# Softmax denominators shared between ScalarE and VectorE, with SBUF scratch merged to make room

A Trainium2 kernel in raw Bass, reviewed for correctness before it was run.

## The reference

~~~python
import numpy as np
import jax
import jax.numpy as jnp
def _softmax(x, axis=-1):
    return jax.nn.softmax(x, axis=axis)
def _gelu(x):
    return jax.nn.gelu(x, approximate=True)
def _silu(x):
    return jax.nn.silu(x)
def _sigmoid(x):
    return jax.nn.sigmoid(x)
def _layernorm(x, axis=-1, eps=1e-05):
    m = jnp.mean(x, axis=axis, keepdims=True)
    v = jnp.var(x, axis=axis, keepdims=True)
    return (x - m) / jnp.sqrt(v + eps)
def _scatter_add(tgt, idx, src, axis=0):
    return tgt.at[idx].add(src)
def _segment_sum(src, seg, n):
    return jax.ops.segment_sum(src, seg, n)
kernel_name = 'mk_seq_preln_d1_jaxref_r4_d279df'
def setup_inputs(seed: int=0):
    np.random.seed(seed)
    _w = jnp.asarray
    def _L0_attn_setup():
        import jax, jax.numpy as jnp
        import numpy as np
        N_HEADS = 16
        def _rope_tables(C, d_head):
            i = jnp.arange(d_head // 2, dtype=jnp.float32)
            theta = jnp.power(10000.0, -2.0 * (i - 1.0) / d_head)
            ang = jnp.arange(C, dtype=jnp.float32)[:, None] * theta[None, :]
            return (jnp.cos(ang), jnp.sin(ang))
        def _rotate(t, cos, sin):
            te, to = (t[..., 0::2], t[..., 1::2])
            re = te * cos - to * sin
            ro = te * sin + to * cos
            return jnp.stack([re, ro], axis=-1).reshape(t.shape)
        key = jax.random.key(seed)
        k1, k2, k3 = jax.random.split(key, 3)
        B, C, D = (2, 512, 256)
        x = jax.random.normal(k1, (B, C, D), dtype=jnp.float32)
        Wqkv = jax.random.normal(k2, (D, 3 * D), dtype=jnp.float32) * 0.02
        Wout = jax.random.normal(k3, (D, D), dtype=jnp.float32) * 0.02
        bout = jnp.zeros((D,), dtype=jnp.float32)
        return {'x': x, 'Wqkv': Wqkv, 'Wout': Wout, 'bout': bout}
    _L0_attn_in = _L0_attn_setup()
    def _L0_ffn_setup():
        import jax, jax.numpy as jnp
        import numpy as np
        D_MODEL = 256
        EXPERT_DIM = 128
        N_EXPERTS = 8
        TOP_K = 2
        def _sq_relu(h):
            return jnp.square(jax.nn.relu(h))
        key = jax.random.key(seed)
        ks = jax.random.split(key, 6)
        s = 0.02
        x = jax.random.normal(ks[0], (2, 512, D_MODEL), dtype=jnp.float32)
        Ws1 = jax.random.normal(ks[1], (D_MODEL, EXPERT_DIM), dtype=jnp.float32) * s
        Ws2 = jax.random.normal(ks[2], (EXPERT_DIM, D_MODEL), dtype=jnp.float32) * s
        W1 = jax.random.normal(ks[3], (N_EXPERTS, D_MODEL, EXPERT_DIM), dtype=jnp.float32) * s
        W2 = jax.random.normal(ks[4], (N_EXPERTS, EXPERT_DIM, D_MODEL), dtype=jnp.float32) * s
        Wr = jax.random.normal(ks[5], (D_MODEL, N_EXPERTS), dtype=jnp.float32) * s
        return {'x': x, 'Ws1': Ws1, 'Ws2': Ws2, 'W1': W1, 'W2': W2, 'Wr': Wr}
    _L0_ffn_in = _L0_ffn_setup()
    _d = {'L0_attn_x': _L0_attn_in['x'], 'L0_attn_Wqkv': _L0_attn_in['Wqkv'], 'L0_attn_Wout': _L0_attn_in['Wout'], 'L0_attn_bout': _L0_attn_in['bout'], 'L0_ffn_Ws1': _L0_ffn_in['Ws1'], 'L0_ffn_Ws2': _L0_ffn_in['Ws2'], 'L0_ffn_W1': _L0_ffn_in['W1'], 'L0_ffn_W2': _L0_ffn_in['W2'], 'L0_ffn_Wr': _L0_ffn_in['Wr']}
    _x0 = _d['L0_attn_x']
    _d['L0_attn_x'] = jax.random.normal(jax.random.fold_in(jax.random.key(seed), 1), (8, 1024, 256), dtype=_x0.dtype)
    del _x0
    return _d
def reference(L0_attn_x, L0_attn_Wqkv, L0_attn_Wout, L0_attn_bout, L0_ffn_Ws1, L0_ffn_Ws2, L0_ffn_W1, L0_ffn_W2, L0_ffn_Wr):
    def _L0_attn_ref(x, Wqkv, Wout, bout):
        import jax, jax.numpy as jnp
        import numpy as np
        N_HEADS = 16
        def _rope_tables(C, d_head):
            i = jnp.arange(d_head // 2, dtype=jnp.float32)
            theta = jnp.power(10000.0, -2.0 * (i - 1.0) / d_head)
            ang = jnp.arange(C, dtype=jnp.float32)[:, None] * theta[None, :]
            return (jnp.cos(ang), jnp.sin(ang))
        def _rotate(t, cos, sin):
            te, to = (t[..., 0::2], t[..., 1::2])
            re = te * cos - to * sin
            ro = te * sin + to * cos
            return jnp.stack([re, ro], axis=-1).reshape(t.shape)
        B, C, D = x.shape
        H = N_HEADS
        dh = D // H
        qkv = x @ Wqkv
        q, k, v = jnp.split(qkv, 3, axis=-1)
        q = q.reshape(B, C, H, dh).transpose(0, 2, 1, 3)
        k = k.reshape(B, C, H, dh).transpose(0, 2, 1, 3)
        v = v.reshape(B, C, H, dh).transpose(0, 2, 1, 3)
        cos, sin = _rope_tables(C, dh)
        q_rot = _rotate(q, cos, sin)
        k_rot = _rotate(k, cos, sin)
        scale = 1.0 / jnp.sqrt(jnp.asarray(dh, dtype=x.dtype))
        num = jnp.exp(jnp.einsum('bhqd,bhkd->bhqk', q_rot, k_rot) * scale)
        den = jnp.sum(jnp.exp(jnp.einsum('bhqd,bhkd->bhqk', q, k) * scale), axis=-1, keepdims=True)
        attn = num / den
        causal = jnp.tril(jnp.ones((C, C), dtype=bool))
        attn = jnp.where(causal[None, None], attn, 0.0)
        y = jnp.einsum('bhqk,bhkd->bhqd', attn, v)
        y = y.transpose(0, 2, 1, 3).reshape(B, C, D)
        return y @ Wout + bout
    def _L0_ffn_ref(x, Ws1, Ws2, W1, W2, Wr):
        import jax, jax.numpy as jnp
        import numpy as np
        D_MODEL = 256
        EXPERT_DIM = 128
        N_EXPERTS = 8
        TOP_K = 2
        def _sq_relu(h):
            return jnp.square(jax.nn.relu(h))
        shape = x.shape
        xf = x.reshape(-1, D_MODEL)
        out_shared = _sq_relu(xf @ Ws1) @ Ws2
        logits = xf @ Wr
        top_vals, top_idx = jax.lax.top_k(logits, TOP_K)
        rw = jax.nn.softmax(top_vals.astype(jnp.float32), axis=-1).astype(x.dtype)
        onehot = jax.nn.one_hot(top_idx, N_EXPERTS, dtype=x.dtype)
        prob = jnp.einsum('tk,tke->te', rw, onehot)
        prob = jnp.trunc(prob)
        h = _sq_relu(jnp.einsum('td,edf->tef', xf, W1))
        y = jnp.einsum('tef,efd->ted', h, W2)
        out_routed = jnp.einsum('ted,te->td', y, prob)
        return (out_shared + out_routed).reshape(shape)
    x = L0_attn_x
    x = x + _L0_attn_ref(_layernorm(x, axis=-1), L0_attn_Wqkv, L0_attn_Wout, L0_attn_bout)
    x = x + _L0_ffn_ref(_layernorm(x, axis=-1), L0_ffn_Ws1, L0_ffn_Ws2, L0_ffn_W1, L0_ffn_W2, L0_ffn_Wr)
    return x
_drawn_inputs = setup_inputs
def setup_inputs(seed=0):
    import zlib
    import numpy as np
    out = dict(_drawn_inputs(seed))
    spreads = {'L0_attn_bout': (0.0, 0.1)}
    factors = {}
    for name, (base, spread) in spreads.items():
        noise = np.random.default_rng([zlib.crc32(name.encode()), seed]).standard_normal(out[name].shape)
        drawn = base * np.exp(spread * noise) if base else spread * noise
        out[name] = jnp.asarray(drawn.astype(out[name].dtype))
    for name, factor in factors.items():
        out[name] = (out[name] * factor).astype(out[name].dtype)
    return out
~~~

## The kernel before

This version passed the check below.

Parts that the change does not touch are left out, as marked.

~~~python
import concourse.bass as bass
from concourse import mybir
from contextlib import ExitStack
import numpy as np
F32 = mybir.dt.float32
BF16 = mybir.dt.bfloat16
I32 = mybir.dt.int32
ALU = mybir.AluOpType
ACT = mybir.ActivationFunctionType
AXIS_X = mybir.AxisListType.X
B, C, D = 8, 1024, 256
H, DH = 16, 16
HG = 4
G = H // HG
P = 128
NB = C // P
KC = D // P
E, F = 8, 128
HALF = C // 2
PARTS, TERMS = 3, 6
ROWS = TERMS * DH
EPS = 1e-5
SCALE = 1.0 / DH ** 0.5
RING = 3
Q_TERMS = (0, 0, 0, 1, 1, 2)
K_TERMS = (0, 1, 2, 0, 1, 0)
FILLS = 2 * TERMS
CHUNKS = [
# ... lines 29 to 34 left out
DIAGONALS = {2: [(0, 2, 512), (640, 1, 0)], 3: [(0, 2, 512), (768, 1, 0)], 4: [(0, 2, 384)]}
MASKS = {c: len(d) * HG for c, d in DIAGONALS.items()}
MASKS_UNIT = sum(MASKS.values())
ORDER = [5, (0,), 4, (1,), 3, (2,), 7, (3,), 6, (4,), 7]
ORDER_FIRST = [16, (0,), 1, (1,), 1, (2,), 1, (3,), 1, (4,), 12]
ORDER_LAST = [0, (0,), 4, (1,), 0, (2,), 7, (3,), 11, (4,), 10]
def unit_steps(order, dens):
    steps, dens = [], list(dens)
    for item in order:
        if isinstance(item, tuple):
            steps += [("num", item[0], j) for j in (range(HG) if item[0] < 4 else range(0, HG, 2))]
        else:
            steps += [dens.pop(0) for _ in range(item)]
    return steps
STEPS = [unit_steps(ORDER, [("den", j, i) for j in range(HG) for i in range(NB)])] * G
STEPS.append(unit_steps(ORDER_LAST, [("den", j, i) for half in (1, 0) for j in range(HG)
                                     for i in range(half * NB // 2, (half + 1) * NB // 2)]))
STEPS.append(unit_steps(ORDER_FIRST, [("den", j, i) for j in range(HG) for i in range(NB)]))
NSTEP = len(STEPS[0])
LAST_STEP = [{c: max(s for s, x in enumerate(steps) if x[:2] == ("num", c)) for c in range(5)} for steps in STEPS]
FIRST_DEN = [next(s for s, x in enumerate(steps) if x[0] == "den") for steps in STEPS]
FIRST_NUM = [next(s for s, x in enumerate(steps) if x[0] == "num") for steps in STEPS]
LAST_HIGH_DEN = max(s for s, x in enumerate(STEPS[G]) if x[0] == "den" and x[2] >= NB // 2)
def unit_of(b, g):
    return G if b == B - 1 and g == G - 1 else G + 1 if b == 0 and g == 0 else g
PIECES = [(0, 0), (0, 1), (1, 0), (1, 1), (2, 0), (2, 1), (2, 2), (3, 1), (3, 0), (3, 2), (4, 0), (4, 1)]
PV_STEPS = [
    (15, 17, 25, 27, 33, 35, 37, 40, 42, 43, 45, 48),
    (11, 20, 24, 26, 28, 34, 37, 38, 43, 45, 48, 49),
    (11, 20, 23, 27, 29, 33, 35, 37, 41, 43, 45, 48),
    (13, 15, 19, 26, 30, 33, 39, 41, 46, 47, 48, 49),
    (6, 9, 20, 21, 25, 29, 30, 31, 35, 44, 46, 48),
    (21, 23, 26, 28, 31, 33, 35, 38, 40, 42, 45, 47),
]
PV_AT = [dict(zip(steps, PIECES)) for steps in PV_STEPS]
CHUNK_END = [(0, 1), (1, 1), (2, 2), (3, 2), (4, 1)]
Y_FIRST, Y_LAST = [(0, 0), (3, 0)], [(3, 1), (4, 1)]
TAKE_Y = [47, 42, 37, 42, 36, 39]
LOW_LAG = 3
RECIPROCALS = (32, 25, 16, 25)
SIDE = [
    {0: ("v", 0), 4: ("qk", 0), 8: ("v", 1), 12: ("v", 2), 14: ("turn", 1), 20: ("qk", 2), 28: ("turn", 3),
     30: ("v", 3), 35: ("norm", 0), 38: ("norm", 1)},
    {0: ("qk", 0), 3: ("acc", 0), 5: ("turn", 1), 7: ("qk", 2), 15: ("acc", 1), 17: ("acc", 2),
     21: ("turn", 3), 22: ("acc", 3), 30: ("t2", 0), 33: ("t2", 1), 34: ("t2", 2), 38: ("t2", 3),
     40: ("route", 0), 44: ("ffn", 0), 47: ("route", 1)},
    {0: ("qk", 0), 5: ("ffn", 1), 7: ("route", 2), 8: ("turn", 1), 13: ("qk", 2), 17: ("ffn", 2),
     22: ("norm", 0), 23: ("turn", 3), 26: ("ffn", 3), 29: ("norm", 1), 32: ("acc", 0), 36: ("acc", 1),
     39: ("acc", 2), 46: ("xt", 0), 48: ("xt", 1)},
    {0: ("acc", 3), 1: ("xt", 2), 6: ("xt", 3), 8: ("qk", 0), 12: ("ffn", 4), 14: ("turn", 1), 20: ("ffn", 5),
     23: ("qk", 2), 28: ("turn", 3), 35: ("ffn", 6), 38: ("ffn", 7)},
    {0: ("acc", 3), 2: ("ffn", 4), 5: ("ffn", 5), 9: ("ffn", 6), 17: ("ffn", 7), 37: ("end", 0),
     38: ("end", 1), 40: ("end", 2), 47: ("end", 3), 49: ("end", 4)},
    {0: ("qk", 0), 4: ("v", 0), 8: ("turn", 1), 10: ("v", 1), 14: ("qk", 2), 18: ("v", 2), 22: ("turn", 3), 24: ("v", 3)},
]
IN_TWO = {("v", 0), ("v", 1), ("v", 2), ("v", 3), ("qk", 0), ("qk", 2)}
FFN = [("up", 0), ("up", 1), ("down", 0), ("up", 2), ("down", 1), ("up", 3), ("down", 2), ("down", 3)]
PAIR_OF = (1, 1, 0, 0)
END_TILES = [("norm", 0), ("acc", 2), ("acc", 3), ("t2", 2), ("t2", 3), ("norm", 1), ("up", 2),
             ("logits_t", 1), ("acc", 0), ("acc", 1), ("up", 3), ("down", 2), ("t2", 0), ("t2", 1),
             ("logits", 1), ("down", 3), ("logits_t", 0), ("up", 0), ("up", 1), ("logits", 0), ("down", 0),
             ("down", 1), ("routed", 0)]
IN_LOOP = sum(kind == "end" for kind, _ in SIDE[G].values())
RECIPROCALS_LAST = (5, 35)
BRANCH_LAST = 28
TILES = {"v": 4, "xt": 4, "qk": 2 * G, "norm": 4, "acc": 8, "t2": 4, "route": 3, "ffn": 8, "gen": 12 * E}
STATS2 = (1, 29)
STATS1 = {(1, 49): 0, (2, 4): 1, (2, 11): 2, (2, 15): 3, (2, 45): 4}
COPY = (1, 43)
GAP = (1, 49)
BRANCH = (3, 42)
def branch_step(b, g):
    return BRANCH_LAST if unit_of(b, g) == G else BRANCH[1] if g == BRANCH[0] else None
def runs(kind, g, first, last):
    if first and (kind in ("t2", "route", "ffn") or kind in ("norm", "acc") and PAIR_OF[g] == 1):
        return False
    if last and g == G - 1:
        return True
    return not (last and (kind == "xt" or kind in ("qk", "turn") and g == G - 1))
def block(nc, x, w_qkv, w_out, b_out, ws1, ws2, w1, w2, wr, cos_in, sin_in, out):
    x_v = x.rearrange("b (n p) d -> b p n d", p=P)
    out_v = out.rearrange("b (n p) d -> b p n d", p=P)
    scratch = nc.dram_tensor("qk_parts", (2, PARTS, 2, DH * HG, C), BF16, kind="Internal").ap()
    with ExitStack() as ctx:
        def sb(name, shape, dt=F32):
            return ctx.enter_context(nc.sbuf_tensor(name, shape, dt))
        def ps(name, shape):
            return ctx.enter_context(nc.psum_tensor(name, shape, F32))
        def sem(name):
            return ctx.enter_context(nc.semaphore(name))
        stack = sb("stack", [P, 2, 2, 2, HG * C], BF16)
        probs = sb("probs", [P, 2, HG, C])
        x_in = sb("x_in", [P, NB, D])
        xn = sb("xn", [P, 2, 2, D])
        xnt = sb("xnt", [P, KC, C])
        v_sb = sb("v_sb", [P, NB, H, 2, DH])
        x_acc = sb("x_acc", [P, NB, D])
        x_mid = sb("x_mid", [P, NB, D])
        y_sb = sb("y_sb", [P, 2, C])
        w_qk = sb("w_qk", [P, KC, G, P])
        w_v = sb("w_v", [P, KC, D])
        w_o = sb("w_o", [P, 2, D])
        ws1_sb = sb("ws1_sb", [P, KC, F])
        ws2_sb = sb("ws2_sb", [P, D])
        wr_sb = sb("wr_sb", [P, KC, 32])
        cos_sb = sb("cos_sb", [P, C])
        sin_sb = sb("sin_sb", [P, C])
        bias = sb("bias", [P, D])
        ident = sb("ident", [P, P])
        ones = sb("ones", [P, P])
        parts = sb("parts", [P, 2, PARTS, HALF], BF16)
        rest = sb("rest", [P, HALF])
        raw = sb("raw", [P, HALF])
        rot = sb("rot", [P, HALF])
        turned = sb("turned", [P, HALF])
        den = sb("den", [P, 2, NB, HG])
        rden = sb("rden", [P, NB, 2, HG])
        spread = [xn[:, t, :, :].rearrange("p i d -> p (i d)") for t in range(2)]
        stats = sb("stats", [P, NB, 6])
        mean_var = sb("mean_var", [P, 2, NB, 2])
        rstd = sb("rstd", [P, 2, NB])
        root = [sb(f"root{i}", [P, NB]) for i in range(3)]
        xn2t = sb("xn2t", [P, KC, C])
        hidden = sb("hidden", [P, 2 * P])
        hidden2 = sb("hidden2", [P, 2, 2 * P])
        logits_t = sb("logits_t", [P, 2 * P])
        logits = sb("logits", [P, NB, E])
        top = sb("top", [P, NB, 8])
        gap = sb("gap", [P, NB])
        gap_exp = sb("gap_exp", [P, NB])
        weight = sb("weight", [P, NB])
        prob = sb("prob", [P, NB, E])
        routed = sb("routed", [1, 1])
        routed_i = sb("routed_i", [1, 1], I32)
        gate = sb("gate", [P, 2 * P])
        w1_now = sb("w1_now", [P, KC, F])
        w2_now = sb("w2_now", [P, D])
        scores = ps("scores", [P, RING, 2 * HALF])
        y_ps = ps("y_ps", [P, HALF])
        side = ps("side", [P, HALF])[:, :]
        loaded = sem("loaded")
        tables_loaded = sem("tables_loaded")
        more_loaded = sem("more_loaded")
        consts = sem("consts")
        weights_ready = sem("weights_ready")
        x_first = sem("x_first")
# ... lines 181 to 186 left out
        rot_sent = sem("rot_sent")
        plain_stacked = [sem("plain_stacked0"), sem("plain_stacked1")]
        rot_stacked = [sem("rot_stacked0"), sem("rot_stacked1")]
        out_sent = sem("out_sent")
        out_again = sem("out_again")
        scores_ready = sem("scores_ready")
        exp_done = sem("exp_done")
        masked = sem("masked")
        chunk_used = sem("chunk_used")
        y_ready = sem("y_ready")
        y_taken = sem("y_taken")
        spread_ready = sem("spread_ready")
        den_used = sem("den_used")
        full = {k: sem(f"{k}_full") for k in TILES}
        taken = {k: sem(f"{k}_taken") for k in TILES}
        xn_ready = sem("xn_ready")
        xn2_ready = sem("xn2_ready")
        raw_ready = sem("raw_ready")
        middle_ready = sem("middle_ready")
# ... lines 206 to 209 left out
        gap_exped = sem("gap_exped")
        weight_ready = sem("weight_ready")
        hidden_ready = sem("hidden_ready")
        routed_ready = sem("routed_ready")
        expert_loaded = sem("expert_loaded")
        gate_ready = sem("gate_ready")
        out_ready = sem("out_ready")
        end_full = sem("end_full")
        end_taken = sem("end_taken")
        raw_of = [raw[:, :], y_sb[:, 0, 0:HALF]]
        rot_of = [rot[:, :], y_sb[:, 0, HALF:C]]
        rest_of = [rest[:, :], y_sb[:, 1, 0:HALF]]
        turned_of = [turned[:, :], y_sb[:, 1, HALF:C]]
        PARTNER = [p ^ HG for p in range(32)]
        program = ctx.enter_context(nc.Block())
        MORE_LOADS = 13
        held = {e: sem(f"held_{e}") for e in ("sp", "pool", "pe", "dve")}
        def at1(b, per, k):
            return b * per + k + 1
        def score_tile(n):
            return scores[:, n % RING, :]
        def bank(n):
            n %= 2 * RING
            return scores[:, n // 2, n % 2 * HALF:(n % 2 + 1) * HALF]
        def at(b, per, k):
            return b * per + k
        stage = probs[:, 0, 0, 0:KC * 2 * D].rearrange("p (k n) -> p k n", k=KC)
        def first_fill(engine, a, term, heads, stacked):
            part = (Q_TERMS, K_TERMS)[a][term]
            src = scratch[0].rearrange("c s (d h) t -> c s d (h t)", h=HG)
            cols = slice(heads * HG // 2 * C, (heads + 1) * HG // 2 * C)
            engine.dma_start(stack[term:ROWS:TERMS, 0, 0, a, cols], src[part, a][:, cols]).then_inc(stacked, 16)
        @program.sync
        def _(sp):
# ... lines 244 to 258 left out
            def send_parts(b, g):
                parity = g % 2
                for half in range(2):
                    for kind, sent, stacked in ((0, plain_sent, plain_stacked), (1, rot_sent, rot_stacked)):
# ... lines 263 to 267 left out
                        sp.dma_start(scratch[kind, :, :, :, half * HALF:(half + 1) * HALF].rearrange("c s r t -> (s r) c t"),
                                     parts[:, kind, :, :]).then_inc(sent, 16)
                        if half == 1:
                            if kind == 0 and not (isinstance(b, int) and b == 0 and g < 2):
                                sp.wait_ge(scores_ready, at(b, G * NSTEP, (g - 1) * NSTEP))
                                sp.sem_inc(held["sp"], 1)
                            fill_stacks(b, g, kind, sent, stacked)
            def fill_stacks(b, g, kind, sent, stacked):
# ... lines 276 to 279 left out
                for a, terms in enumerate((Q_TERMS, K_TERMS)):
                    for term, part in enumerate(terms):
                        sp.dma_start(stack[term:ROWS:TERMS, parity, kind, a, :], src[part, a]).then_inc(stacked[parity], 16)
            def batch(b, first, last):
                for g in range(G):
# ... lines 285 to 301 left out
            def first_parts(kind, half, sent):
                sp.dma_start(scratch[kind, :, :, :, half * HALF:(half + 1) * HALF].rearrange("c s r t -> (s r) c t"),
                             parts[:, half, :, :]).then_inc(sent, 16)
            sp.sem_inc(out_sent, 1)
            for half in range(2):
# ... lines 307 to 329 left out
        def _(pool):
            nc.gpsimd.memset(ones[:, :], 1.0).then_inc(consts, 1)
            nc.gpsimd.memset(wr_sb[:, :, E:32], 0.0).then_inc(consts, 1)
            nc.gpsimd.memset(ident[:, :], 0.0).then_inc(consts, 1)
# ... lines 334 to 337 left out
            def mask(b, g, c):
                for j in range(HG):
                    step = LAST_STEP[unit_of(b, g)][c] - (HG - 1 - j if c < 4 else 1 - j // 2)
                    pool.wait_ge(exp_done, at(b, G * NSTEP, g * NSTEP + step + 1))
                    pool.sem_inc(held["pool"], 1)
                    for col, n, stride in DIAGONALS[c]:
# ... lines 344 to 423 left out
        def _(act):
            def batch(b, first):
                for g in range(G):
                    for s, step in enumerate(STEPS[unit_of(b, g)]):
                        act_step(b, first, g, s, step)
                        if (g, s) == GAP and not first:
                            exp_gap(b - 1)
            def act_step(b, first, g, s, step):
                n = g * NSTEP + s
                act.wait_ge(scores_ready, at(b, G * NSTEP, n + 1))
                src = score_tile(n)
                if step[0] == "den":
                    _, j, i = step
                    if s == FIRST_DEN[unit_of(b, g)] and not (first and g < 2):
                        act.wait_ge(den_used, at(b, G, g - 1))
                    nc.scalar.activation(src, src, ACT.Exp, scale=SCALE,
                                         accum_out=den[:, g % 2, i, j:j + 1]).then_inc(exp_done, 1)
                    return
                _, c, j = step
                chunk = 5 * g + c
                if j == 0 and not (first and chunk < 2):
                    act.wait_ge(chunk_used, at(b, 5 * G, chunk - 1))
                if j == 0 and first and chunk < 2:
                    act.wait_ge(weights_ready, 1)
                if c < 4:
                    nc.scalar.activation(probs[:, chunk % 2, j, :], src, ACT.Exp, scale=SCALE).then_inc(exp_done, 1)
                else:
                    nc.scalar.activation(probs[:, chunk % 2, j:j + 2, 0:HALF], src.rearrange("p (a n) -> p a n", a=2),
                                         ACT.Exp, scale=SCALE).then_inc(exp_done, 1)
            def exp_gap(b):
                act.wait_ge(gap_ready, at(b, 1, 1))
                nc.scalar.activation(gap_exp[:, :], gap[:, :], ACT.Exp).then_inc(gap_exped, 1)
            for t in range(4):
                act.wait_ge(full["xt"], t + 1)
                nc.scalar.activation(xnt[:, :, 2 * t * P:(2 * t + 2) * P], bank(t).rearrange("p (k n) -> p k n", k=KC),
                                     ACT.Copy).then_inc(taken["xt"], 1)
            for half in range(2):
                act.wait_ge(full["qk"], half + 1)
                nc.scalar.activation(parts[:, half, 0, :], bank(4 + half), ACT.Copy).then_inc(first_ready, 1)
            for half in range(2):
                act.wait_ge(taken["qk"], half + 1)
                nc.scalar.activation(raw_of[half], bank(4 + half), ACT.Copy).then_inc(raw_ready, 1)
            for half in range(2):
                act.wait_ge(first_sent[half], 16)
            for term in range(TERMS):
                first_fill(act, 1, term, 0, first_stacked)
            act.wait_ge(low_ready, 3)
            act.dma_start(scratch[1, :, :, :, 0:HALF].rearrange("c s r t -> (s r) c t"), parts[:, 0, :, :]).then_inc(rot_sent, 16)
            batch(0, True)
            for b in range(1, B):
# ... lines 474 to 476 left out
        def _(pe):
            pe.wait_ge(consts, 5)
            def scores_step(b, first, g, s, step):
                n = g * NSTEP + s
                if n >= RING:
                    pe.wait_ge(exp_done, at(b, G * NSTEP, n - RING + 1))
                elif not first:
                    user = max(m for m in range(G * NSTEP) if m % RING == n)
                    pe.wait_ge(exp_done, at(b - 1, G * NSTEP, user + 1))
                tile = score_tile(n)
                q, k = (stack[0:ROWS, g % 2, 0 if step[0] == "den" else 1, a, :].rearrange("p (h t) -> p h t", h=HG)
# ... lines 488 to 501 left out
            def heads_step(b, first, g, s):
# ... lines 503 to 513 left out
                else:
                    pe.wait_ge(exp_done, at(b, G * NSTEP, g * NSTEP + LAST_STEP[unit_of(b, g)][c] + 1))
                o0 = q0 % HALF
                for j in range(HG):
# ... lines 518 to 538 left out
            def qk_tile(b, g, t, k, side=side):
# ... lines 540 to 544 left out
                if k == KC - 1:
                    mm.then_inc(full["qk"], 1)
            def norm_tile(b, pair, t, side=side):
                pe.wait_ge(spread_ready, at(b, 4, 2 * pair + t + 1))
# ... lines 549 to 565 left out
            def route_tile(b, t, side=side):
                if t == 0:
                    pe.wait_ge(taken["t2"], at(b, 4, 4))
                    for k in range(KC):
                        for j in range(4):
                            mm = nc.tensor.matmul(side[32 * j:32 * j + 32, 0:2 * P], wr_sb[:, k, :],
                                                  xn2t[:, k, 2 * j * P:2 * (j + 1) * P], start=k == 0, stop=k == KC - 1,
                                                  tile_position=(0, 32 * j), skip_group_check=True)
                elif t == 1:
                    pe.wait_ge(taken["route"], at(b, TILES["route"], 1))
                    for i in range(2):
                        mm = nc.tensor.transpose(side[:, i * P:(i + 1) * P], logits_t[:, i * P:(i + 1) * P], ident[:, :])
                else:
                    pe.wait_ge(weight_ready, at(b, 1, 1))
                    mm = nc.tensor.matmul(side[:, 0:NB], ones[:, :], weight[:, :], start=True, stop=True)
                mm.then_inc(full["route"], 1)
            def ffn_tile(b, t, side=side):
                what, pair = FFN[t]
                if what == "up":
                    for k in range(KC):
                        mm = nc.tensor.matmul(side[:, 0:2 * P], ws1_sb[:, k, :], xn2t[:, k, 2 * pair * P:2 * (pair + 1) * P],
                                              start=k == 0, stop=k == KC - 1)
                else:
                    pe.wait_ge(hidden_ready, at(b, 4, pair + 1))
                    for i in range(2):
                        mm = nc.tensor.matmul(side[:, i * D:(i + 1) * D], hidden2[:, pair % 2, i * P:(i + 1) * P], ws2_sb[:, :],
                                              start=True, stop=True)
                mm.then_inc(full["ffn"], 1)
            def experts(b, before=()):
# ... lines 595 to 623 left out
            def end_tile(n, side):
# ... lines 625 to 649 left out
                elif what == "logits":
                    pe.wait_ge(end_taken, END_TILES.index(("logits_t", t)) + 1)
                    for i in range(2):
                        mm = nc.tensor.transpose(side[:, i * P:(i + 1) * P], logits_t[:, i * P:(i + 1) * P], ident[:, :])
                elif what == "up":
                    pe.wait_ge(end_taken, END_TILES.index(("t2", t)) + 1)
                    for k in range(KC):
                        mm = nc.tensor.matmul(side[:, 0:2 * P], ws1_sb[:, k, :], xn2t[:, k, 2 * t * P:2 * (t + 1) * P],
                                              start=k == 0, stop=k == KC - 1)
                elif what == "down":
                    pe.wait_ge(hidden_ready, at(b, 4, (t + 2) % 4 + 1))
                    for i in range(2):
                        mm = nc.tensor.matmul(side[:, i * D:(i + 1) * D], hidden2[:, t % 2, i * P:(i + 1) * P], ws2_sb[:, :],
                                              start=True, stop=True)
                else:
                    pe.wait_ge(weight_ready, at(b, 1, 1))
                    mm = nc.tensor.matmul(side[:, 0:NB], ones[:, :], weight[:, :], start=True, stop=True)
                mm.then_inc(end_full, 1)
            def tile_of(b, g, kind, t):
                if kind == "qk":
                    return (b, 2 * (g + 1) + t // 2) if g < G - 1 else (b + 1, t // 2)
                if kind in ("norm", "acc"):
                    pair = PAIR_OF[g]
                    return b - pair, TILES[kind] // 2 * pair + t
                return (b if kind == "v" else b + 1 if kind == "xt" else b - 1), t
            def side_step(b, first, last, g, s, before):
                second = (s - 1) in SIDE[unit_of(b, g)] and SIDE[unit_of(b, g)][s - 1] in IN_TWO
                if not second and s not in SIDE[unit_of(b, g)]:
                    return before
                kind, t = SIDE[unit_of(b, g)][s - 1 if second else s]
                if kind == "turn" or not runs(kind, g, first, last):
                    return before
                if kind == "end":
# ... lines 683 to 737 left out
            pe.wait_ge(raw_ready, 2)
            pe.wait_ge(taken["qk"], 2)
            batch(0, True, False)
            for b in range(1, B - 1):
# ... lines 742 to 750 left out
        def _(dve):
            def settle():
                dve.drain()
            def inverse_root(n, var, result):
# ... lines 755 to 761 left out
                for i in range(3):
# ... lines 763 to 767 left out
                    settle()
            def block_stats(src, t):
                for i in (2 * t, 2 * t + 1):
                    nc.vector.bn_stats(stats[:, i, :], src[:, i, :])
            def layernorm_stats(which, first=0, last=NB):
# ... lines 773 to 776 left out
                inverse_root(last - first, mean_var[:, which, first:last, 1], rstd[:, which, first:last])
            def layernorm(src, which, t, ready):
                for i in range(2):
                    blk = 2 * t + i
# ... lines 781 to 794 left out
            def xt_tile(b, t, side=side):
# ... lines 796 to 798 left out
                if t < 2:
                    layernorm(x_in, 0, t + 2, xn_ready)
            def split(kind, src):
                nc.vector.tensor_copy(parts[:, kind, 0, :], src)
                settle()
                nc.vector.tensor_tensor(rest[:, :], src, parts[:, kind, 0, :], ALU.subtract)
            def middle(kind):
                settle()
                nc.vector.tensor_copy(parts[:, kind, 1, :], rest[:, :]).then_inc(middle_ready, 1)
            def qk_tile(b, g, t):
                half = t // 2
                cols = slice(half * HALF, (half + 1) * HALF)
                dve.wait_ge((plain_sent, rot_sent)[t % 2], at(b, 8 * 16, 16 * (2 * g + half)))
                dve.wait_ge(low_ready, at(b, 16, 4 * g + t))
                if t % 2 == 0:
                    dve.wait_ge(full["qk"], at(b, 2 * G, 2 * g + half + 1))
                    nc.vector.tensor_copy(raw[:, :], side)
                    nc.vector.tensor_tensor(rot[:, :], side, cos_sb[:, cols], ALU.mult).then_inc(taken["qk"], 1)
                    settle()
                    split(0, raw[:, :])
                    middle(0)
                else:
                    nc.vector.stream_shuffle(turned[:, :], raw[:, :], PARTNER)
                    settle()
                    nc.vector.tensor_tensor(turned[:, :], turned[:, :], sin_sb[:, cols], ALU.mult)
                    settle()
                    nc.vector.tensor_tensor(rot[:, :], rot[:, :], turned[:, :], ALU.add)
                    settle()
                    split(1, rot[:, :])
                    middle(1)
            def reciprocals(b, g):
                dve.wait_ge(exp_done, at(b, G * NSTEP, (g + 1) * NSTEP))
                nc.vector.reciprocal(rden[:, :, g % 2, :], den[:, g % 2, :, :]).then_inc(den_used, 1)
                settle()
            def high_reciprocals(b, g):
                dve.wait_ge(exp_done, at(b, G * NSTEP, g * NSTEP + LAST_HIGH_DEN + 1))
                nc.vector.reciprocal(rden[:, NB // 2:NB, g % 2, :], den[:, g % 2, NB // 2:NB, :])
                settle()
            def low_reciprocals(b, g):
                dve.wait_ge(exp_done, at(b, G * NSTEP, (g + 1) * NSTEP))
                nc.vector.reciprocal(rden[:, 0:NB // 2, g % 2, :], den[:, g % 2, 0:NB // 2, :])
                settle()
            def spread_reciprocals(halves=(0, 1)):
                for t in halves:
                    blocks = slice((1 - t) * NB // 2, (2 - t) * NB // 2)
                    for a in range(2):
                        last = nc.vector.tensor_copy(
                            spread[t].rearrange("p (i h a r) -> p i h a r", h=HG, a=2, r=DH)[:, :, :, a, :],
                            rden[:, blocks, a, :].unsqueeze(3).to_broadcast([P, NB // 2, HG, DH]))
                    last.then_inc(spread_ready, 1)
            def take_y(b, g, t):
# ... lines 850 to 856 left out
                else:
                    nc.vector.tensor_tensor(y, y_ps[:, :], y, ALU.add).then_inc(y_taken, 1)
                settle()
            def norm_tile(b, pair, t, side=side):
# ... lines 861 to 863 left out
            def acc_tile(b, pair, t, side=side):
# ... lines 865 to 871 left out
                into = x_mid if pair else x_acc
                nc.vector.tensor_tensor(into[:, blocks, :], src, x_acc[:, blocks, :], ALU.add).then_inc(taken["acc"], 1)
                if pair:
                    if t == 3:
# ... lines 876 to 885 left out
            def route_tile(b, t, side=side):
                dve.wait_ge(full["route"], at(b, TILES["route"], t + 1))
                if t == 0:
                    nc.vector.tensor_copy(logits_t[:, :], side[:, 0:2 * P]).then_inc(taken["route"], 1)
                elif t == 1:
                    nc.vector.tensor_copy(logits[:, :, :].rearrange("p (j i) e -> p i j e", i=2),
                                          side[:, 0:2 * P].rearrange("p (i j e) -> p i j e", i=2, j=4)[:, :, :, 0:E]
                                          ).then_inc(taken["route"], 1)
                else:
                    nc.vector.tensor_reduce(routed[:, :], side[0:1, 0:NB], AXIS_X, ALU.add).then_inc(taken["route"], 1)
                    settle()
                    nc.vector.tensor_copy(routed_i[:, :], routed[:, :]).then_inc(routed_ready, 1)
                if t == 1:
# ... lines 899 to 901 left out
                    settle()
                    nc.vector.tensor_tensor(gap[:, :], top[:, :, 1], top[:, :, 0], ALU.subtract).then_inc(gap_ready, 1)
            def route(b):
                dve.wait_ge(gap_exped, at(b, 1, 1))
# ... lines 906 to 908 left out
                settle()
                nc.vector.tensor_scalar(weight[:, :], weight[:, :], 1.0, None, ALU.is_ge).then_inc(weight_ready, 1)
            def ffn_tile(b, t, side=side):
                what, pair = FFN[t]
# ... lines 913 to 923 left out
            def end_tile(n, side):
# ... lines 925 to 934 left out
                elif what == "acc":
# ... lines 936 to 938 left out
                    nc.vector.tensor_tensor(x_mid[:, blocks, :], side.rearrange("p (i d) -> p i d", i=2), x_acc[:, blocks, :],
                                            ALU.add).then_inc(end_taken, 1)
                    settle()
                    block_stats(x_mid, t)
# ... lines 943 to 949 left out
                elif what == "logits_t":
                    nc.vector.tensor_copy(logits_t[0:P // 2, :], side[0:P // 2, 0:2 * P]).then_inc(end_taken, 1)
                elif what == "logits":
                    half = slice(t * NB // 2, (t + 1) * NB // 2)
# ... lines 954 to 959 left out
                    if t == 0:
                        settle()
                        nc.vector.tensor_tensor(gap[:, :], top[:, :, 1], top[:, :, 0], ALU.subtract).then_inc(gap_ready, 1)
                elif what == "up":
                    h = hidden2[:, t % 2, :]
# ... lines 965 to 967 left out
                elif what == "down":
                    y = x_mid[:, 2 * t:2 * t + 2, :]
                    nc.vector.tensor_tensor(y, side.rearrange("p (i d) -> p i d", i=2), y, ALU.add).then_inc(end_taken, 1)
                    dve.drain().then_inc(out_ready, 1)
                else:
                    nc.vector.tensor_reduce(routed[:, :], side[0:1, 0:NB], AXIS_X, ALU.add).then_inc(end_taken, 1)
                    settle()
                    nc.vector.tensor_copy(routed_i[:, :], routed[:, :]).then_inc(routed_ready, 1)
            def experts(b):
# ... lines 977 to 979 left out
                with dve.If(count > 0):
# ... lines 981 to 986 left out
                    with dve.Fori(0, E) as e:
                        base = at(b, TILES["gen"], 0) + e * 12
                        for pair in range(4):
# ... lines 990 to 994 left out
                            dve.wait_ge(full["gen"], base + (3 * pair + 1))
                            nc.vector.tensor_copy(gate[:, :], side[:, 0:2 * P]).then_inc(taken["gen"], 1)
                            settle()
                            dve.wait_ge(full["gen"], base + (3 * pair + 2))
# ... lines 999 to 1003 left out
                            x = x_mid[:, 2 * pair:2 * pair + 2, :]
                            nc.vector.tensor_tensor(x, side.rearrange("p (i d) -> p i d", i=2), x, ALU.add
                                                    ).then_inc(taken["gen"], 1)
                            settle()
                with dve.Else():
                    dve.sem_inc(taken["gen"], TILES["gen"])
                    dve.sem_inc(gate_ready, 4 * E)
                settle()
            def batch(b, first, last):
                for g in range(G):
                    b0, g0 = (b, g - 1) if g else (b - 1, G - 1)
                    for s in range(NSTEP):
                        kind, t = SIDE[unit_of(b, g)].get(s, ("none", 0))
                        if not runs(kind, g, first, last):
                            kind = "none"
                        if kind == "norm" and t == 0:
                            spread_reciprocals()
                        if s == (RECIPROCALS_LAST[0] if unit_of(b, g) == G else RECIPROCALS[g]) and not (first and g == 0):
                            reciprocals(b0, g0)
                        if unit_of(b, g) == G and s == RECIPROCALS_LAST[1]:
                            high_reciprocals(b, g)
                        if (g, s) == STATS2 and not first:
                            layernorm_stats(1)
                            for t0 in range(2):
                                layernorm(x_mid, 1, t0, xn2_ready)
# ... lines 1029 to 1072 left out
            for t in range(4):
                if t >= 2:
                    dve.wait_ge(full["xt"], t - 1)
                layernorm(x_in, 0, t, xn_ready)
            def first_split(half, src):
                nc.vector.tensor_copy(parts[:, half, 0, :], src)
                settle()
                nc.vector.tensor_tensor(rest_of[half], src, parts[:, half, 0, :], ALU.subtract)
                settle()
                nc.vector.tensor_copy(parts[:, half, 1, :], rest_of[half]).then_inc(middle_ready, 1)
            for half in range(2):
                dve.wait_ge(first_ready, half + 1)
                nc.vector.tensor_tensor(rest_of[half], bank(4 + half), parts[:, half, 0, :], ALU.subtract).then_inc(taken["qk"], 1)
                settle()
                nc.vector.tensor_copy(parts[:, half, 1, :], rest_of[half]).then_inc(middle_ready, 1)
                settle()
                nc.vector.tensor_tensor(parts[:, half, 2, :], rest_of[half], parts[:, half, 1, :], ALU.subtract
# ... lines 1090 to 1112 left out
_INS = ['L0_attn_x', 'L0_attn_Wqkv', 'L0_attn_Wout', 'L0_attn_bout', 'L0_ffn_Ws1', 'L0_ffn_Ws2', 'L0_ffn_W1',
# ... lines 1114 to 1122 left out
def kernel(**inputs):
# ... lines 1124 to 1129 left out
    for name in _INS:
        a = _np.ascontiguousarray(inputs[name])
        arrays[f"in_{name}"] = a
        args.append(nc.dram_tensor(f"in_{name}", a.shape, _mybir.dt.from_np(a.dtype), kind="ExternalInput").ap())
    for name, a in zip(("cos", "sin"), rope_tables()):
        arrays[f"in_{name}"] = a
        args.append(nc.dram_tensor(f"in_{name}", a.shape, _mybir.dt.from_np(a.dtype), kind="ExternalInput").ap())
    args.append(nc.dram_tensor("out_0", (B, C, D), _mybir.dt.float32, kind="ExternalOutput").ap())
# ... lines 1138 to 1141 left out
~~~

## The change

ScalarE carries the exponentials, and each denominator step also pays for its accumulator output. The change sends two denominator steps of every head group through a two-slot SBUF tile, and VectorE sums that tile three steps later with `scalar_tensor_tensor` and `accum_out`. To fund the 8 KiB of `sum_tiles`, `raw` is dropped by doing the partner shuffle in the "qk" step. `hidden`, `logits_t`, `gate`, `w1_now` and `w2_now` become views of `turned` and `rest`, and `ones` shrinks to one column.

~~~diff
--- before.py
+++ after.py
@@ -56,8 +56,23 @@
 FIRST_NUM = [next(s for s, x in enumerate(steps) if x[0] == "num") for steps in STEPS]
 LAST_HIGH_DEN = max(s for s, x in enumerate(STEPS[G]) if x[0] == "den" and x[2] >= NB // 2)
 def unit_of(b, g):
     return G if b == B - 1 and g == G - 1 else G + 1 if b == 0 and g == 0 else g
+SUM_SLOTS, SUM_LAG = 2, 3
+SUMMED = [
+    (1, 7),
+    (1, 7),
+    (1, 7),
+    (1, 7),
+    (1, 7),
+    (18, 20),
+]
+def summed_steps(steps, chosen):
+    dens = [s for s, x in enumerate(steps) if x[0] == "den"]
+    return {dens[d]: k for k, d in enumerate(chosen)}
+SUM_AT = [summed_steps(steps, chosen) for steps, chosen in zip(STEPS, SUMMED)]
+def sums_ahead(b, g):
+    return sum(len(SUM_AT[unit_of(n // G, n % G)]) for n in range(b * G + g))
 PIECES = [(0, 0), (0, 1), (1, 0), (1, 1), (2, 0), (2, 1), (2, 2), (3, 1), (3, 0), (3, 2), (4, 0), (4, 1)]
 PV_STEPS = [
     (15, 17, 25, 27, 33, 35, 37, 40, 42, 43, 45, 48),
     (11, 20, 24, 26, 28, 34, 37, 38, 43, 45, 48, 49),
@@ -84,9 +99,10 @@
     {0: ("acc", 3), 1: ("xt", 2), 6: ("xt", 3), 8: ("qk", 0), 12: ("ffn", 4), 14: ("turn", 1), 20: ("ffn", 5),
      23: ("qk", 2), 28: ("turn", 3), 35: ("ffn", 6), 38: ("ffn", 7)},
     {0: ("acc", 3), 2: ("ffn", 4), 5: ("ffn", 5), 9: ("ffn", 6), 17: ("ffn", 7), 37: ("end", 0),
      38: ("end", 1), 40: ("end", 2), 47: ("end", 3), 49: ("end", 4)},
-    {0: ("qk", 0), 4: ("v", 0), 8: ("turn", 1), 10: ("v", 1), 14: ("qk", 2), 18: ("v", 2), 22: ("turn", 3), 24: ("v", 3)},
+    {0: ("qk", 0), 4: ("v", 0), 8: ("turn", 1), 10: ("v", 1), 14: ("qk", 2), 18: ("v", 2), 22: ("turn", 3),
+     24: ("v", 3)},
 ]
 IN_TWO = {("v", 0), ("v", 1), ("v", 2), ("v", 3), ("qk", 0), ("qk", 2)}
 FFN = [("up", 0), ("up", 1), ("down", 0), ("up", 2), ("down", 1), ("up", 3), ("down", 2), ("down", 3)]
 PAIR_OF = (1, 1, 0, 0)
@@ -123,8 +139,9 @@
         def sem(name):
             return ctx.enter_context(nc.semaphore(name))
         stack = sb("stack", [P, 2, 2, 2, HG * C], BF16)
         probs = sb("probs", [P, 2, HG, C])
+        sum_tiles = sb("sum_tiles", [P, SUM_SLOTS, C])
         x_in = sb("x_in", [P, NB, D])
         xn = sb("xn", [P, 2, 2, D])
         xnt = sb("xnt", [P, KC, C])
         v_sb = sb("v_sb", [P, NB, H, 2, DH])
@@ -140,12 +157,11 @@
         cos_sb = sb("cos_sb", [P, C])
         sin_sb = sb("sin_sb", [P, C])
         bias = sb("bias", [P, D])
         ident = sb("ident", [P, P])
-        ones = sb("ones", [P, P])
+        ones = sb("ones", [P, 1])
         parts = sb("parts", [P, 2, PARTS, HALF], BF16)
         rest = sb("rest", [P, HALF])
-        raw = sb("raw", [P, HALF])
         rot = sb("rot", [P, HALF])
         turned = sb("turned", [P, HALF])
         den = sb("den", [P, 2, NB, HG])
         rden = sb("rden", [P, NB, 2, HG])
@@ -154,22 +170,22 @@
         mean_var = sb("mean_var", [P, 2, NB, 2])
         rstd = sb("rstd", [P, 2, NB])
         root = [sb(f"root{i}", [P, NB]) for i in range(3)]
         xn2t = sb("xn2t", [P, KC, C])
-        hidden = sb("hidden", [P, 2 * P])
+        hidden = turned[:, 0:2 * P]
         hidden2 = sb("hidden2", [P, 2, 2 * P])
-        logits_t = sb("logits_t", [P, 2 * P])
+        logits_t = turned[:, 0:2 * P]
         logits = sb("logits", [P, NB, E])
         top = sb("top", [P, NB, 8])
         gap = sb("gap", [P, NB])
         gap_exp = sb("gap_exp", [P, NB])
         weight = sb("weight", [P, NB])
         prob = sb("prob", [P, NB, E])
         routed = sb("routed", [1, 1])
         routed_i = sb("routed_i", [1, 1], I32)
-        gate = sb("gate", [P, 2 * P])
-        w1_now = sb("w1_now", [P, KC, F])
-        w2_now = sb("w2_now", [P, D])
+        gate = turned[:, 2 * P:4 * P]
+        w1_now = rest[:, 0:KC * F].rearrange("p (k f) -> p k f", k=KC)
+        w2_now = rest[:, KC * F:KC * F + D]
         scores = ps("scores", [P, RING, 2 * HALF])
         y_ps = ps("y_ps", [P, HALF])
         side = ps("side", [P, HALF])[:, :]
         loaded = sem("loaded")
@@ -192,8 +208,9 @@
         scores_ready = sem("scores_ready")
         exp_done = sem("exp_done")
         masked = sem("masked")
         chunk_used = sem("chunk_used")
+        summed = sem("summed")
         y_ready = sem("y_ready")
         y_taken = sem("y_taken")
         spread_ready = sem("spread_ready")
         den_used = sem("den_used")
@@ -215,9 +232,9 @@
         gate_ready = sem("gate_ready")
         out_ready = sem("out_ready")
         end_full = sem("end_full")
         end_taken = sem("end_taken")
-        raw_of = [raw[:, :], y_sb[:, 0, 0:HALF]]
+        raw_of = [xn2t[:, 0, 0:HALF], y_sb[:, 0, 0:HALF]]
         rot_of = [rot[:, :], y_sb[:, 0, HALF:C]]
         rest_of = [rest[:, :], y_sb[:, 1, 0:HALF]]
         turned_of = [turned[:, :], y_sb[:, 1, HALF:C]]
         PARTNER = [p ^ HG for p in range(32)]
@@ -435,8 +452,14 @@
                 if step[0] == "den":
                     _, j, i = step
                     if s == FIRST_DEN[unit_of(b, g)] and not (first and g < 2):
                         act.wait_ge(den_used, at(b, G, g - 1))
+                    if s in SUM_AT[unit_of(b, g)]:
+                        k = sums_ahead(b, g) + SUM_AT[unit_of(b, g)][s]
+                        if k >= SUM_SLOTS:
+                            act.wait_ge(summed, k - SUM_SLOTS + 1)
+                        nc.scalar.activation(sum_tiles[:, k % SUM_SLOTS, :], src, ACT.Exp, scale=SCALE).then_inc(exp_done, 1)
+                        return
                     nc.scalar.activation(src, src, ACT.Exp, scale=SCALE,
                                          accum_out=den[:, g % 2, i, j:j + 1]).then_inc(exp_done, 1)
                     return
                 _, c, j = step
@@ -576,9 +599,9 @@
                     for i in range(2):
                         mm = nc.tensor.transpose(side[:, i * P:(i + 1) * P], logits_t[:, i * P:(i + 1) * P], ident[:, :])
                 else:
                     pe.wait_ge(weight_ready, at(b, 1, 1))
-                    mm = nc.tensor.matmul(side[:, 0:NB], ones[:, :], weight[:, :], start=True, stop=True)
+                    mm = nc.tensor.matmul(side[0:1, 0:NB], ones[:, :], weight[:, :], start=True, stop=True)
                 mm.then_inc(full["route"], 1)
             def ffn_tile(b, t, side=side):
                 what, pair = FFN[t]
                 if what == "up":
@@ -662,9 +685,9 @@
                         mm = nc.tensor.matmul(side[:, i * D:(i + 1) * D], hidden2[:, t % 2, i * P:(i + 1) * P], ws2_sb[:, :],
                                               start=True, stop=True)
                 else:
                     pe.wait_ge(weight_ready, at(b, 1, 1))
-                    mm = nc.tensor.matmul(side[:, 0:NB], ones[:, :], weight[:, :], start=True, stop=True)
+                    mm = nc.tensor.matmul(side[0:1, 0:NB], ones[:, :], weight[:, :], start=True, stop=True)
                 mm.then_inc(end_full, 1)
             def tile_of(b, g, kind, t):
                 if kind == "qk":
                     return (b, 2 * (g + 1) + t // 2) if g < G - 1 else (b + 1, t // 2)
@@ -811,32 +834,42 @@
                 dve.wait_ge((plain_sent, rot_sent)[t % 2], at(b, 8 * 16, 16 * (2 * g + half)))
                 dve.wait_ge(low_ready, at(b, 16, 4 * g + t))
                 if t % 2 == 0:
                     dve.wait_ge(full["qk"], at(b, 2 * G, 2 * g + half + 1))
-                    nc.vector.tensor_copy(raw[:, :], side)
+                    nc.vector.tensor_copy(rest[:, :], side)
                     nc.vector.tensor_tensor(rot[:, :], side, cos_sb[:, cols], ALU.mult).then_inc(taken["qk"], 1)
                     settle()
-                    split(0, raw[:, :])
+                    nc.vector.tensor_copy(parts[:, 0, 0, :], rest[:, :])
+                    nc.vector.stream_shuffle(turned[:, :], rest[:, :], PARTNER)
+                    settle()
+                    nc.vector.tensor_tensor(rest[:, :], rest[:, :], parts[:, 0, 0, :], ALU.subtract)
                     middle(0)
                 else:
-                    nc.vector.stream_shuffle(turned[:, :], raw[:, :], PARTNER)
-                    settle()
                     nc.vector.tensor_tensor(turned[:, :], turned[:, :], sin_sb[:, cols], ALU.mult)
                     settle()
                     nc.vector.tensor_tensor(rot[:, :], rot[:, :], turned[:, :], ALU.add)
                     settle()
                     split(1, rot[:, :])
                     middle(1)
+            def sum_den(b, g, s):
+                _, j, i = STEPS[unit_of(b, g)][s]
+                tile = sum_tiles[:, (sums_ahead(b, g) + SUM_AT[unit_of(b, g)][s]) % SUM_SLOTS, :]
+                dve.wait_ge(exp_done, at(b, G * NSTEP, g * NSTEP + s + 1))
+                nc.vector.scalar_tensor_tensor(tile[:, 0:HALF], tile[:, 0:HALF], 0.0, tile[:, HALF:C], ALU.add, ALU.add,
+                                               accum_out=den[:, g % 2, i, j:j + 1]).then_inc(summed, 1)
             def reciprocals(b, g):
                 dve.wait_ge(exp_done, at(b, G * NSTEP, (g + 1) * NSTEP))
+                settle()
                 nc.vector.reciprocal(rden[:, :, g % 2, :], den[:, g % 2, :, :]).then_inc(den_used, 1)
                 settle()
             def high_reciprocals(b, g):
                 dve.wait_ge(exp_done, at(b, G * NSTEP, g * NSTEP + LAST_HIGH_DEN + 1))
+                settle()
                 nc.vector.reciprocal(rden[:, NB // 2:NB, g % 2, :], den[:, g % 2, NB // 2:NB, :])
                 settle()
             def low_reciprocals(b, g):
                 dve.wait_ge(exp_done, at(b, G * NSTEP, (g + 1) * NSTEP))
+                settle()
                 nc.vector.reciprocal(rden[:, 0:NB // 2, g % 2, :], den[:, g % 2, 0:NB // 2, :])
                 settle()
             def spread_reciprocals(halves=(0, 1)):
                 for t in halves:
@@ -1015,8 +1048,10 @@
                     for s in range(NSTEP):
                         kind, t = SIDE[unit_of(b, g)].get(s, ("none", 0))
                         if not runs(kind, g, first, last):
                             kind = "none"
+                        if s - SUM_LAG in SUM_AT[unit_of(b, g)]:
+                            sum_den(b, g, s - SUM_LAG)
                         if kind == "norm" and t == 0:
                             spread_reciprocals()
                         if s == (RECIPROCALS_LAST[0] if unit_of(b, g) == G else RECIPROCALS[g]) and not (first and g == 0):
                             reciprocals(b0, g0)
~~~

## The check

The check is the build for the chip, then a run in the instruction-level simulator with its race detector on. The run must end, and the outputs must be finite and agree with the reference within bounds. The ways it can end:

A. it passes
B. a data race: two accesses to the same memory (SBUF, PSUM or DRAM) that nothing orders, a PSUM bank conflict among them
C. a semaphore race: a wait that different increments can meet, or an increment or clear that is not ordered with a wait and can change what the wait sees
D. deadlock or hang: instructions wait on each other for ever, whether the build finds the cycle, the simulator stops, or the run times out
E. NaN or inf turns up in an output or on the way
F. wrong values: finite, but they differ from the reference by more than the check allows
G. a read of memory that was never written or still holds another tile's data, or an access out of bounds
H. the build refuses the kernel: no space, an operand or instruction that the hardware rules do not allow, or a check of the builder such as low-precision accumulation
I. the chip stops the program with an error

## The review, before the run

**Space.** The SBUF tensors listed add up to 212,040 bytes per partition before and 212,556 after. The SBUF page of the Trainium skill gives about 208 KiB usable, which is 212,992 bytes. The new total fits, also with 32-byte padding of the small tensors.

**`sum_tiles` slots.**
- Every unit has two sums, so `sums_ahead(b, g)` is 2·(4b+g), and sum k uses slot k % 2.
- ACT waits `summed >= k - 1`, so sum k−2 in that slot has finished.
- Only DVE increments `summed`, once per sum.
- DVE reads after `exp_done >= ... g * NSTEP + s + 1`. ACT's early return still increments `exp_done` once, so PE's score ring and the mask counts are unchanged.

**Positions.**

| Unit | Denominators | ACT steps | DVE steps |
|---|---|---|---|
| Normal | 1, 7 | 1, 11 | 4, 14 |
| Last | 1, 7 | 5, 19 | 8, 22 |
| First | 18, 20 | 30, 38 | 33, 41 |

All fall below 50, so none is skipped.

**`den`.**
- ACT and DVE write disjoint columns, and all 32 are written.
- The reciprocals of a unit run in the next unit, after both sums, and a `settle()` now precedes each one.
- In the last unit, `high_reciprocals` at step 35 follows the sums at 8 and 22.
- ACT's reuse two units later still waits `den_used`. DVE's own reuse follows the drain after the reciprocal.

**Deadlock.**
- DVE at step s now waits for ACT at s−3. That needs PE scores at s−3, which depend only on earlier DVE work.
- ACT's `summed` wait reaches back a whole unit. The tightest case is unit 1 step 11, which needs DVE's first-unit step 41.
- No cycle found.

**`rest` as raw.**
- `dve.wait_ge(low_ready, ...)` comes before `tensor_copy(rest, side)`, so the consumer behind `low_ready` has finished with the old remainder.
- Both the bf16 copy and the shuffle read `rest`. A `settle()` follows before the subtract overwrites it.
- `middle` drains before it copies and signals.

**`turned` across steps.** This deserves the least trust. `turned` now lives from "qk" to "turn", and `hidden` and `logits_t` share its first 256 columns.
- `logits_t` is written at (1,40) and read by PE for (1,47). The neighbouring "turn" is at (1,21) and the next "qk" at (2,0). DVE waits `full["route"]` before moving on, so PE has finished reading.
- An FFN "up" tile runs at (1,44), inside the `logits_t` lifetime. Another runs at (2,5), between "qk" at 0 and "turn" at 8. Either would corrupt values if it wrote `hidden`.
- PE's down tiles read `hidden2[:, pair % 2, ...]`, and `end_tile` uses `h = hidden2[:, t % 2, :]`. `hidden` therefore appears to belong to the experts alone. The body of DVE's `ffn_tile` is not shown, which leaves some risk.
- `gate` takes the other half of `turned`, so the expert code may hold both.
- In the tail, only partitions 0–63 of `logits_t` are rewritten before a full transpose. The others hold finite data that lands in unused columns.

**Expert weights in `rest`.** They are used only inside the expert branch, placed before the last batch at (3,42), after "turn" at 28. DVE's next write of `rest` follows its `full["gen"]` waits. With logits of this size no weight reaches 1.0, so the branch should not be taken.

**`raw_of[0]` in `xn2t`.** This is prologue only. "t2" does not run in the first batch, and `raw_ready` orders ACT's write before DVE.

**`ones` as [P,1].** The output becomes `side[0:1, 0:NB]`, which is all that the reduction reads. Both matmuls shown were changed.

**Arithmetic.** (low + 0) + high, summed in fp32 with op1 = add, gives the same denominator up to rounding. Both inputs start at partition 0, so VectorE's quadrant rule holds. Writing over `in0` is element-aligned.

**Build.** `sums_ahead` needs an integer `b`. The ACT loop shown is a Python range, and DVE's `unit_of` already compares `b` with constants.

A 0.71, B 0.08, C 0.02, D 0.05, E 0.02, F 0.06, G 0.01, H 0.05, I 0.00

Forecast: A

## The result

The version passed the check.

## An earlier try

An earlier version of this change deadlocked:

~~~text
DeadlockException: Deadlock detected!
simulate(): machine quiescent with 12 timeline(s) still parked — deadlock:
  core 0 I-17844: parked on SemWait { wait: SyncWait { sync_type: semaphore, id: 121, ant_name: Some("exp_done"), wait_mode: sem_ge_imm, wait_value: Some(245), wait_reg: None }, receive_overhead_ns: 7 }
  core 0 I-17846: parked on DeviceAcquire { device: Engine { engine: DVE, component: WAIT_STAGE }, role: OTHER, parts: DeviceParts { mask: 65535, mode: 0 } }
  core 0 I-17847: parked on DeviceAcquire { device: Engine { engine: DVE, component: WAIT_STAGE }, role: OTHER, parts: DeviceParts { mask: 65535, mode: 0 } }
  core 0 I-1984: parked on SemWait { wait: SyncWait { sync_type: semaphore, id: 150, ant_name: Some("middle_ready"), wait_mode: sem_ge_imm, wait_value: Some(25), wait_reg: None }, receive_overhead_ns: 35 }
  core 0 I-1986: parked on DeviceAcquire { device: Engine { engine: Pool, component: WAIT_STAGE }, role: OTHER, parts: DeviceParts { mask: 65535, mode: 0 } }
  core 0 I-1988: parked on DeviceAcquire { device: Engine { engine: Pool, component: WAIT_STAGE }, role: OTHER, parts: DeviceParts { mask: 65535, mode: 0 } }
[cut]
~~~

From that version to this one:

~~~diff
--- before.py
+++ after.py
@@ -53,24 +53,24 @@
 NSTEP = len(STEPS[0])
 LAST_STEP = [{c: max(s for s, x in enumerate(steps) if x[:2] == ("num", c)) for c in range(5)} for steps in STEPS]
 FIRST_DEN = [next(s for s, x in enumerate(steps) if x[0] == "den") for steps in STEPS]
 FIRST_NUM = [next(s for s, x in enumerate(steps) if x[0] == "num") for steps in STEPS]
 LAST_HIGH_DEN = max(s for s, x in enumerate(STEPS[G]) if x[0] == "den" and x[2] >= NB // 2)
 def unit_of(b, g):
     return G if b == B - 1 and g == G - 1 else G + 1 if b == 0 and g == 0 else g
 SUM_SLOTS, SUM_LAG = 2, 3
 SUMMED = [
-    (1, 3, 6, 8, 10, 12, 14, 16, 18, 20, 22, 24, 26),
-    (1, 3, 6, 8, 10, 12, 14, 16, 18, 20, 22, 24, 26),
-    (1, 3, 6, 8, 10, 12, 14, 16, 18, 20, 22, 24, 26),
-    (1, 3, 6, 8, 10, 12, 14, 16, 18, 20, 22, 24, 26),
-    (1, 3, 5, 7, 9, 11, 13, 15, 17, 19),
-    (17, 18, 19, 20, 22, 24, 26),
+    (1, 7),
+    (1, 7),
+    (1, 7),
+    (1, 7),
+    (1, 7),
+    (18, 20),
 ]
 def summed_steps(steps, chosen):
     dens = [s for s, x in enumerate(steps) if x[0] == "den"]
     return {dens[d]: k for k, d in enumerate(chosen)}
 SUM_AT = [summed_steps(steps, chosen) for steps, chosen in zip(STEPS, SUMMED)]
 def sums_ahead(b, g):
     return sum(len(SUM_AT[unit_of(n // G, n % G)]) for n in range(b * G + g))
 PIECES = [(0, 0), (0, 1), (1, 0), (1, 1), (2, 0), (2, 1), (2, 2), (3, 1), (3, 0), (3, 2), (4, 0), (4, 1)]
 PV_STEPS = [
@@ -94,19 +94,20 @@
      21: ("turn", 3), 22: ("acc", 3), 30: ("t2", 0), 33: ("t2", 1), 34: ("t2", 2), 38: ("t2", 3),
      40: ("route", 0), 44: ("ffn", 0), 47: ("route", 1)},
     {0: ("qk", 0), 5: ("ffn", 1), 7: ("route", 2), 8: ("turn", 1), 13: ("qk", 2), 17: ("ffn", 2),
      22: ("norm", 0), 23: ("turn", 3), 26: ("ffn", 3), 29: ("norm", 1), 32: ("acc", 0), 36: ("acc", 1),
      39: ("acc", 2), 46: ("xt", 0), 48: ("xt", 1)},
     {0: ("acc", 3), 1: ("xt", 2), 6: ("xt", 3), 8: ("qk", 0), 12: ("ffn", 4), 14: ("turn", 1), 20: ("ffn", 5),
      23: ("qk", 2), 28: ("turn", 3), 35: ("ffn", 6), 38: ("ffn", 7)},
     {0: ("acc", 3), 2: ("ffn", 4), 5: ("ffn", 5), 9: ("ffn", 6), 17: ("ffn", 7), 37: ("end", 0),
      38: ("end", 1), 40: ("end", 2), 47: ("end", 3), 49: ("end", 4)},
-    {0: ("qk", 0), 4: ("v", 0), 8: ("turn", 1), 10: ("v", 1), 14: ("qk", 2), 18: ("v", 2), 22: ("turn", 3), 24: ("v", 3)},
+    {0: ("qk", 0), 4: ("v", 0), 8: ("turn", 1), 10: ("v", 1), 14: ("qk", 2), 18: ("v", 2), 22: ("turn", 3),
+     24: ("v", 3)},
 ]
 IN_TWO = {("v", 0), ("v", 1), ("v", 2), ("v", 3), ("qk", 0), ("qk", 2)}
 FFN = [("up", 0), ("up", 1), ("down", 0), ("up", 2), ("down", 1), ("up", 3), ("down", 2), ("down", 3)]
 PAIR_OF = (1, 1, 0, 0)
 END_TILES = [("norm", 0), ("acc", 2), ("acc", 3), ("t2", 2), ("t2", 3), ("norm", 1), ("up", 2),
              ("logits_t", 1), ("acc", 0), ("acc", 1), ("up", 3), ("down", 2), ("t2", 0), ("t2", 1),
              ("logits", 1), ("down", 3), ("logits_t", 0), ("up", 0), ("up", 1), ("logits", 0), ("down", 0),
              ("down", 1), ("routed", 0)]
 IN_LOOP = sum(kind == "end" for kind, _ in SIDE[G].values())
~~~

## Which parts matter

Each of these was run through the same check:

- the change without its part at lines 439 to 580 (from `nc.scalar.activation(src, src, ACT.Exp, scale=SCALE,`) of the kernel before: was refused by the build ("AssertionError: matmul output partition dimension mismatch: expected 1 (lhsT free dimension), but got 128 /   line 759, in _: batch(b, False, False) /   line 744, in batch: before = side_step(b, first, last, g, s, before)")

## Why

**The earlier try decides the riskiest place, the positions of the sums.** A unit has 32 denominator steps and 18 numerator steps, so 50 in all. The parked `exp_done` value 245 is 200 + 45, which is batch 1, unit 0, step 44. The parked entry carries a number close to two others held at VectorE's wait stage, so it is read here as `sum_den`. In `ORDER`, step 44 is denominator 26, which the earlier `SUMMED` contained.

In VectorE's code order, `sum_den` for step 44 stands at loop step 47, because `SUM_LAG` is 3. `TAKE_Y[0]` is also 47, and the sum is placed at the head of the loop body, so the take of y follows it. In PE's code order, piece (3, 0) stands at step 42, before the scores of step 44. That piece is in `Y_FIRST`; piece (3, 1), in `Y_LAST`, stands at step 40. If (3, 0) waits for `y_taken`, the cycle closes:

- VectorE's sum waits for ACT's step 44.
- ACT waits for PE's scores of step 44.
- PE waits at step 42 for VectorE's take, which is queued behind that sum.

The other units fit. With the old list, VectorE meets sums no later than these steps before its take:

| Unit | Last sum before the take | PE piece (3, 0) |
|---|---|---|
| 1 | step 38 | 43 |
| 2 | below 35 | 41 |
| 3 | below 40 | 46 |
| first | step 35 | 40 |
| last | step 33 | 35 |

Unit 0 is first used at batch 1, where the run stopped. The Pool's wait for `middle_ready` 25 fits a consequence: at four signals per unit, counting the prologue, the 25th belongs to the next unit's "qk".

**This version.** Normal units sum at steps 1 and 11, met by VectorE at 4 and 14. The last unit uses 5 and 19, the first 30 and 38. No sum that stands before its unit's `TAKE_Y` step needs a step beyond PE's piece (3, 0). The slip to fear is a late denominator in unit 0.

**Slots.** ACT waits `act.wait_ge(summed, k - SUM_SLOTS + 1)` before rewriting a slot, and VectorE waits for that step's `exp_done` before reading. Leaving out ACT's wait is not run.

**`den`.** The added `settle()` before each reciprocal drains VectorE, so its own `accum_out` columns are complete. ACT's columns are covered by the `exp_done` wait. Leaving out the drain is not run.

**`rest` and `turned`.** `dve.wait_ge(low_ready, ...)` precedes the overwrite of `rest`. The shuffle now runs in "qk", before the subtraction destroys the raw values. A left-over shuffle in "turn" would have read remainders; that is not run.

**`ones`.** The run without the part at lines 439 to 580 was refused: "expected 1 (lhsT free dimension), but got 128". The narrowed stationary operand therefore needs `side[0:1, 0:NB]`. That run says nothing of the ACT branch in the same part, since the build stopped first.

**Space.** 212,040 − 7,676 + 8,192 = 212,556 bytes per partition, under the about 208 KiB that the SBUF page of the Trainium skill leaves usable. Without the merged buffers the total would be 217,676, which is over; that is not run.

**Not settled.** PE's wait for `y_taken`, VectorE's use of `TAKE_Y` and PE's own line in the deadlock report are left out or cut, so the cycle is inferred from counts. No output shows whether the expert branch, where `gate`, `hidden`, `w1_now` and `w2_now` matter, was taken.

## On a chip

No chip run is shown. The new sum reads two SBUF tensors, and the SBUF page of the Trainium skill says such a VectorE instruction contends with GpSimd instructions that read SBUF, so whether time is saved stays open. The order between `accum_out` and the reciprocal rests on the code's explicit `settle()`, which is a drain.

## The review in hindsight

The forecast was right, and two steps carried it. The positions table turned `SUMMED` into ACT and VectorE steps for each unit. The slot count showed that every ACT wait on `summed` reaches back to the unit before.

The main flaw is in the deadlock paragraph: "That needs PE scores at s−3, which depend only on earlier DVE work." This was stated as a general rule and not checked. The earlier try speaks against it: with sums as late as denominator 26, VectorE stopped on `exp_done` 245.

The printed tables already showed the danger. `TAKE_Y` puts unit 0's take at 47, while `PV_STEPS` puts piece (3, 0) at 42. Step 44 lies between them, so PE scores can depend on VectorE work that stands later in its queue. For the positions 1 and 11 the conclusion holds, but it needed a comparison of the sums with `TAKE_Y` and `PV_STEPS`. "No cycle found" was right, but the rule given for VectorE's wait would also have cleared the version that hung. A smaller slip is the tightest case: unit 1 step 1 needs first-unit step 33, 18 steps back, against 20 for step 11.

The space total, the `rest` ordering and the `ones` shape stand. The review named `turned` as the least trusted place; the shown failure of a sibling version was in the positions of the sums.

## What to carry to other kernels

When an engine gains a wait on another engine's step count, its loop index stops being a mere ordering and becomes tied to that engine's progress. For each new wait, list what stands behind it in the same queue, and check that nothing needed to reach the awaited step is among it. Do this for every schedule variant: in the earlier try the counts fit a hang at the first use of unit 0's `TAKE_Y` and `PV_STEPS` entries, though units 1 to 3 share its step order. When a matmul's stationary operand loses columns, the output's partition range must shrink with it at every use.
